# A change to a kernel

A Trainium2 kernel in Tile. Each change is traced through the code before it is run; then its result is given, and at the end why.

## The inputs

The reference program's inputs, by name, type and shape:

~~~text
x: float32 [1, 128, 256]
ctx_768: float32 [1, 12544, 192]
L0_xattn_Wq: float32 [256, 256]
L0_xattn_bq: float32 [256]
L0_xattn_Wk: float32 [192, 256]
L0_xattn_bk: float32 [256]
L0_xattn_Wv: float32 [192, 256]
L0_xattn_bv: float32 [256]
L0_xattn_W1: float32 [256, 512]
L0_xattn_b1: float32 [512]
L0_xattn_W2: float32 [512, 256]
L0_xattn_b2: float32 [256]
L0_attn_c_attn_w: float32 [256, 768]
L0_attn_c_attn_b: float32 [768]
L0_attn_c_proj_w: float32 [256, 256]
L0_attn_c_proj_b: float32 [256]
L0_ffn_Wg: float32 [256, 8]
L0_ffn_bg: float32 [8]
L0_ffn_W1: float32 [8, 256, 1024]
L0_ffn_b1: float32 [8, 1024]
L0_ffn_W2: float32 [8, 1024, 256]
L0_ffn_b2: float32 [8, 256]
L1_xattn_Wq: float32 [256, 1024]
L1_xattn_Wk: float32 [192, 1024]
L1_xattn_Wv: float32 [192, 1024]
L1_xattn_Wo: float32 [1024, 256]
L1_xattn_bo: float32 [256]
L1_attn_W: float32 [256, 256]
L1_ffn_router_kernel_DE: float32 [256, 8]
L1_ffn_kernel_gating_EDF: float32 [8, 256, 512]
L1_ffn_kernel_up_EDF: float32 [8, 256, 512]
L1_ffn_kernel_down_EFD: float32 [8, 512, 256]
~~~

## The kernel

This version passes the check below. Parts that the changes do not touch are left out, as marked.

~~~python
# ... lines 1 to 4 stand in the diff
from concourse.masks import make_identity
from concourse._compat import with_exitstack
F32 = mybir.dt.float32
AF = mybir.ActivationFunctionType
ALU = mybir.AluOpType
AX = mybir.AxisListType
P = 128
D = 256
C = 192
SK = 12544
# ... lines 15 to 20 stand in the diff
COL_BQ, COL_BK, COL_XB1, COL_AQK, COL_B1 = 0, 2, 4, 8, 12
COLS = 76
@with_exitstack
# ... lines 24 to 40 stand in the diff
        k, n = ap.shape
        t = pool.tile([P, k // P, n], F32, tag=tag or name, name=name)
        nc.sync.dma_start(t, ap.rearrange("(c p) n -> p c n", p=P))
        return t
    def context_weight(pool, name, ap):
        n = ap.shape[1]
        lo = pool.tile([P, n], F32, tag=name + "_lo", name=name + "_lo")
        hi = pool.tile([P, n], F32, tag=name + "_hi", name=name + "_hi")
        nc.sync.dma_start(lo, ap[0:P, :])
        nc.sync.dma_start(hi[0:64, :], ap[P:C, :])
        nc.sync.dma_start(hi[64:P, :], ap[P:C, :])
        return lo, hi
    ident = const.tile([P, P], F32, name="ident")
    make_identity(nc, ident)
    ones = const.tile([P, P], F32, name="ones")
    nc.gpsimd.memset(ones, 1.0)
    headmask = const.tile([P, 8], F32, name="headmask")
    nc.gpsimd.memset(headmask, 1.0)
    nc.gpsimd.affine_select(
        out=headmask, in_=headmask, compare_op=ALU.is_ge, fill=0.0, base=0,
        pattern=[[-16, 8]], channel_multiplier=1,
    )
    nc.gpsimd.affine_select(
# ... lines 64 to 69 stand in the diff
        out=causal, in_=causal, compare_op=ALU.is_ge, fill=-1e10, base=0,
        pattern=[[-1, P]], channel_multiplier=1,
    )
    rank = const.tile([P, NE], F32, name="rank")
    for e in range(NE):
        nc.gpsimd.memset(rank[:, e : e + 1], float(NE - e))
    eps = const.tile([P, 1], F32, name="eps")
    nc.gpsimd.memset(eps, EPS)
    rows = const.tile([1, ROWS], F32, name="rows")
    cols = const.tile([P, COLS], F32, name="cols")
    nc.sync.dma_start(cols, a["cols"])
    nc.sync.dma_start(rows, a["rows"])
    def add_row(ps, off, n, start=False, rows=rows):
        nc.tensor.matmul(ps, ones[0:1, :], rows[0:1, off : off + n], start=start, stop=True)
# ... lines 84 to 95 left out
    def transposed(pool, t, n, name, tag):
        tT = pool.tile([P, n, P], F32, tag=tag, name=name)
        for g in range(0, n, 4):
            m = min(4, n - g)
            pt = ps_t(f"{name}_ps{g}")
            for i in range(m):
                nc.tensor.transpose(pt[:, i * P : (i + 1) * P], t[:, (g + i) * P : (g + i + 1) * P], ident)
            nc.vector.tensor_copy(tT[:, g : g + m, :].rearrange("p c n -> p (c n)"), pt[:, : m * P])
        return tT
# ... lines 105 to 108 left out
    def block_diagonal(pool, qT, chunk, qbd):
        nc.vector.tensor_tensor(
            qbd[:, 8 * chunk : 8 * chunk + 8, :],
            qT.unsqueeze(1).to_broadcast([P, 8, P]),
            headmask.unsqueeze(2).to_broadcast([P, 8, P]),
            ALU.mult,
        )
    def normalised(pool, acc, hd, name):
        rden = small.tile([P, NH], F32, tag="rden", name=name + "_rden")
        nc.vector.reciprocal(rden, acc[:, :, hd])
        o = pool.tile([P, NH, hd], F32, tag="o", name=name)
        nc.vector.tensor_tensor(
# ... lines 121 to 257 stand in the diff
        pr = small.tile([P, NE], F32, tag="r_e", name=name + "_e")
        nc.scalar.activation(pr, logits, AF.Exp, bias=nmax)
        tot = small.tile([P, 1], F32, tag="r_tot", name=name + "_tot")
        nc.vector.tensor_reduce(tot, pr, AX.X, ALU.add)
        rtot = small.tile([P, 1], F32, tag="r_rtot", name=name + "_rtot")
        nc.vector.reciprocal(rtot, tot)
        prob = small.tile([P, NE], F32, tag="r_p", name=name + "_p")
        nc.vector.tensor_scalar(prob, pr, rtot, None, ALU.mult)
        best = []
        for i in range(2):
# ... lines 268 to 271 left out
            first = small.tile([P, 1], F32, tag=f"r_first{i}", name=f"{name}_first{i}")
# ... lines 273 to 280 left out
        return best
    def combined(best, ws, scale, name):
        w = small.tile([P, NE], F32, tag="r_w", name=name + "_w")
        nc.vector.tensor_scalar(w, best[0][1], ws[0], None, ALU.mult)
        w2 = small.tile([P, NE], F32, tag="r_w2", name=name + "_w2")
        nc.vector.scalar_tensor_tensor(w2, best[1][1], ws[1], w, ALU.mult, ALU.add)
        w3 = small.tile([P, NE], F32, tag="r_w3", name=name + "_w3")
# ... lines 288 to 308 stand in the diff
                    nc.tensor.matmul(
                        pq[:, :P], xwq[:, c, j * P : (j + 1) * P], xnT[:, c, :], start=(c == 0), stop=(c == 1)
                    )
                qT = work.tile([P, P], F32, tag="qT", name=f"x0_qT{j}", bufs=2)
# ... lines 313 to 323 stand in the diff
                for c in range(2):
                    nc.tensor.matmul(
# ... lines 326 to 332 stand in the diff
                    ALU.add, ALU.max,
                )
            py = ps_mm("x0_py")
            for f in range(4):
# ... lines 337 to 342 stand in the diff
            kT = work.tile([P, 2, P], F32, name="a0_kT")
            for j in range(4):
# ... lines 345 to 351 stand in the diff
                    qT = work.tile([P, P], F32, tag="qT", name=f"a0_qT{j}", bufs=2)
                    nc.vector.tensor_scalar(qT, pq[:, :P], b, 0.25, ALU.add, ALU.mult)
                    block_diagonal(work, qT, j, qbd)
                else:
# ... lines 356 to 362 stand in the diff
            nc.vector.tensor_copy(v[:, :, 0:16], pv[:, :D].rearrange("p (h d) -> p h d", d=16))
            acc = work.tile([P, NH, 17], F32, name="a0_acc")
            for g in range(2):
                st = ps_wide(f"a0_s{g}").rearrange("p a (b n) -> p (a b) n", n=P)
                for e in range(8):
                    nc.tensor.matmul(st[:, e, :], qbd[:, 8 * g + e, :], kT[:, g, :], start=True, stop=True)
                sm = work.tile([P, 8, P], F32, tag="sm", name=f"a0_sm{g}", bufs=2)
# ... lines 370 to 376 left out
                pT = transposed(work, p.rearrange("p e n -> p (e n)"), 8, f"a0_pT{g}", tag="apT")
                av = ps_mm(f"a0_av{g}")
# ... lines 379 to 384 left out
                )
            o = normalised(work, acc, 16, "a0_o")
            oT = transposed(work, o, 2, "a0_oT", tag="oT")
            py = ps_mm("a0_py")
            for c in range(2):
                nc.tensor.matmul(py[:, :D], oT[:, c, :], cpw[:, c, :], start=(c == 0), stop=False)
            add_row(py[:, :D], ROW_PROJ, D)
# ... lines 392 to 400 stand in the diff
            nc.tensor.matmul(pl[:, :NE], xnT[:, c, :], wg[:, c, :], start=(c == 0), stop=False)
        add_row(pl[:, :NE], ROW_BG, NE)
        best = router(pl[:, :NE], "f0")
        den = small.tile([P, 1], F32, tag="den", name="f0_den")
        nc.vector.tensor_scalar(den, best[0][0], best[1][0], 1e-6, ALU.add, ALU.add)
        rden = small.tile([P, 1], F32, tag="rden1", name="f0_rden")
# ... lines 407 to 419 stand in the diff
            nc.vector.tensor_tensor(hb, st, b1.unsqueeze(2).to_broadcast([P, 8, P]), ALU.add)
            hT = work.tile([P, 8, P], F32, tag="hT", name=f"f0_hT{e}")
# ... lines 422 to 440 stand in the diff
            for i in range(4):
# ... lines 442 to 462 stand in the diff
        xn, xnT = layernorm(x, "ln4")
        pc = ps_mm("a1_pc")
        for c in range(2):
            nc.tensor.matmul(pc[:, :D], ones, awT[:, c, :], start=(c == 0), stop=(c == 1))
        wsum = work.tile([P, D], F32, name="a1_wsum")
        nc.scalar.copy(wsum, pc[:, :D])
        ps = ps_mm("a1_ps")
# ... lines 470 to 485 left out
        vs = small.tile([P, 1], F32, tag="s_vs", name="a1_vs")
# ... lines 487 to 493 left out
        rs = small.tile([P, 1], F32, tag="s_rs", name="a1_rs")
# ... lines 495 to 506 left out
    with tc.tile_pool(name="l1f", bufs=2) as work:
        _, xnT = layernorm(x, "ln5")
# ... lines 509 to 513 left out
        nc.vector.tensor_tensor(dif, best[1][0], best[0][0], ALU.subtract)
        e2 = small.tile([P, 1], F32, tag="e2", name="f1_e2")
        nc.scalar.activation(e2, dif, AF.Exp)
        den = small.tile([P, 1], F32, tag="den", name="f1_den")
        nc.vector.tensor_scalar(den, e2, 1.0, None, ALU.add)
        rden = small.tile([P, 1], F32, tag="rden1", name="f1_rden")
# ... lines 520 to 536 stand in the diff
            fuse = work.tile([P, 4, P], F32, tag="fuse", name=f"f1_fuse{e}")
            nc.vector.tensor_tensor(fuse.rearrange("p f n -> p (f n)"), st[:, 1, :], act, ALU.mult)
            py = ps_mm(f"f1_py{e}")
            for f in range(4):
                nc.tensor.matmul(py[:, :D], fuse[:, f, :], wd[:, f, :], start=(f == 0), stop=(f == 3))
            y = xp.tile([P, D], F32, tag="x", name=f"x6_{e}")
# ... lines 543 to 587 left out
~~~

## The check

Each version is built for the chip and then run in the instruction-level simulator with its race detector on. The run must end, and the outputs must be finite and agree with the reference within bounds. A version can fail by a data race, a semaphore race, a deadlock, NaN or inf, wrong values, a read of memory that it has not written, or a refusal by the build. The simulator fills memory that was never written with NaN and refuses most reads of bytes that still belong to an earlier tile. Tile gives a tile its slot at its first write; tiles of one tag take their slots in the order in which the code first writes them, while other ready work may be reordered; a deadlock over slots is found when the kernel is built.

## Change 1, to the kernel above

~~~diff
--- before.py
+++ after.py
@@ -1,4 +1,4 @@
-from contextlib import ExitStack
+from contextlib import ExitStack, contextmanager
 import concourse.bass as bass
 import concourse.tile as tile
 from concourse import mybir
@@ -15,6 +15,8 @@
 NH = 16
 NE = 8
 KB = 512
+SB = 1024
+RING = 27
 EPS = 1e-5
 ROW_BV, ROW_XB2, ROW_AV, ROW_PROJ, ROW_BO, ROW_BG = 0, 256, 512, 768, 1024, 1280
 ROWS = 1288
@@ -24,17 +26,27 @@
 def perceiver(ctx: ExitStack, tc: tile.TileContext, a: dict, out: bass.AP):
     nc = tc.nc
     const = ctx.enter_context(tc.tile_pool(name="const", bufs=1))
-    ctxp = ctx.enter_context(tc.tile_pool(name="ctxp", bufs=1))
-    ffnw = ctx.enter_context(tc.tile_pool(name="ffnw", bufs=2))
+    ring = ctx.enter_context(tc.tile_pool(name="ring", bufs=RING))
     xp = ctx.enter_context(tc.tile_pool(name="xp", bufs=2))
     small = ctx.enter_context(tc.tile_pool(name="small", bufs=4))
-    psum = ctx.enter_context(tc.tile_pool(name="psum", bufs=2, space=bass.MemoryType.PSUM))
-    def ps_wide(name):
-        return psum.tile([P, 2, KB], F32, tag="wide", name=name)
-    def ps_t(name):
-        return psum.tile([P, KB], F32, tag="t", name=name)
-    def ps_mm(name):
-        return psum.tile([P, KB], F32, tag="mm", name=name)
+    banks = {}
+    @contextmanager
+    def psum_pool(name, w):
+        with tc.tile_pool(name=name, bufs=2, space=bass.MemoryType.PSUM) as pool:
+            banks["pool"], banks["w"] = pool, w
+            yield pool
+    def ps_s(name):
+        return banks["pool"].tile([P, 2, KB], F32, tag="s", name=name)
+    def ps_w(name):
+        return banks["pool"].tile([P, KB], F32, tag="w", name=name, bufs=banks["w"])
+    def slot(name):
+        return ring.tile([P, 2 * KB], F32, tag="p", name=name)
+    def slot_weight(name, ap):
+        k, n = ap.shape
+        t = slot(name)[:, : (k // P) * n].rearrange("p (c n) -> p c n", n=n)
+        nc.sync.dma_start(t, ap.rearrange("(c p) n -> p c n", p=P))
+        return t
+    ps_wide, ps_t, ps_mm = ps_s, ps_w, ps_w
     x = xp.tile([P, D], F32, tag="x", name="x0")
     nc.sync.dma_start(x, a["x"][0])
     def weight(pool, name, ap, tag=None):
@@ -64,6 +76,11 @@
         out=headmask, in_=headmask, compare_op=ALU.is_ge, fill=0.0, base=15,
         pattern=[[16, 8]], channel_multiplier=-1,
     )
+    parity = const.tile([P, 2], F32, name="parity")
+    for u in range(2):
+        nc.vector.tensor_reduce(
+            parity[:, u : u + 1], headmask.rearrange("p (i u) -> p u i", u=2)[:, u, :], AX.X, ALU.add
+        )
     causal = const.tile([P, P], F32, name="causal")
     nc.gpsimd.memset(causal, 0.0)
     nc.gpsimd.affine_select(
@@ -121,137 +138,67 @@
             o, acc[:, :, 0:hd], rden.unsqueeze(2).to_broadcast([P, NH, hd]), ALU.mult
         )
         return o.rearrange("p h d -> p (h d)")
-    NB = (SK + KB - 1) // KB
-    ctx_lo, ctx_hi = [], []
-    def load_context():
-        for i in range((NB + 1) // 2):
-            k0 = i * 2 * KB
-            w = min(2 * KB, SK - k0)
-            lo = ctxp.tile([P, w], F32, tag=f"ctx_lo{i}", name=f"ctx_lo{i}")
-            hi = ctxp.tile([P, min(KB, w)], F32, tag=f"ctx_hi{i}", name=f"ctx_hi{i}")
-            nc.sync.dma_start(lo, a["ctxT"][0:P, k0 : k0 + w])
-            for s in range(0, w, KB):
-                n = min(KB, w - s)
-                r = 64 * (s // KB)
-                nc.sync.dma_start(hi[r : r + 64, :n], a["ctxT"][P:C, k0 + s : k0 + s + n])
-            ctx_lo.append(lo)
-            ctx_hi.append(hi)
-    def cross_attention(work, name, hd, head_q, wk, wv, bk=None, bv=None):
-        hpc = P // hd
-        ppc = hpc // 2
-        npair = NH // 2
-        acc = work.tile([P, NH, hd + 1], F32, tag="acc", name=name + "_acc", bufs=1)
-        negmax = [
-            work.tile([P, NH], F32, tag=f"negmax{i}", name=f"{name}_negmax{i}", bufs=1) for i in range(2)
-        ]
-        steps = [(b, p) for b in range(NB) for p in range(npair)]
-        kvs, scores = {}, {}
-        def project(t):
-            b, pair = steps[t]
-            if pair % ppc:
-                return
-            j = pair // ppc
-            n = min(KB, SK - b * KB)
-            nk = n // P
-            lo = ctx_lo[b // 2][:, (b % 2) * KB : (b % 2) * KB + n]
-            r = 64 * (b % 2)
-            hi = ctx_hi[b // 2][r : r + 64, :n]
-            js = slice(j * P, (j + 1) * P)
-            pk = ps_mm(f"{name}_pk{b}_{j}")
-            nc.tensor.matmul(pk[:, :n], wk[0][:, js], lo, start=True, stop=False)
-            nc.tensor.matmul(pk[:, :n], wk[1][r : r + 64, js], hi, start=False, stop=True)
-            kT = work.tile([P, KB], F32, tag="kT", name=f"{name}_kT{b}_{j}", bufs=3)
-            if bk is None:
-                nc.scalar.copy(kT[:, :n], pk[:, :n])
-            else:
-                nc.scalar.activation(kT[:, :n], pk[:, :n], AF.Identity, bias=cols[:, bk + j : bk + j + 1])
-            pv = ps_mm(f"{name}_pv{b}_{j}")
-            for kc in range(nk):
+    NS = (SK + SB - 1) // SB
+    def load_context(pool, name, s, bufs):
+        k0 = s * SB
+        n = min(SB, SK - k0)
+        h = n // 2
+        lo = pool.tile([P, SB], F32, tag="ctx_lo", name=name + "_lo", bufs=bufs)
+        hi = pool.tile([P, SB // 2], F32, tag="ctx_hi", name=name + "_hi", bufs=bufs)
+        nc.sync.dma_start(lo[:, :n], a["ctxT"][0:P, k0 : k0 + n])
+        for r in range(2):
+            nc.sync.dma_start(
+                hi[64 * r : 64 * r + 64, :h], a["ctxT"][P:C, k0 + r * h : k0 + (r + 1) * h]
+            )
+        return lo, hi, h
+    def project_keys(name, wk, cx, j):
+        lo, hi, h = cx
+        ps = [ps_w(f"{name}_{r}") for r in range(2)]
+        js = slice(j * P, (j + 1) * P)
+        def tiled():
+            for r in range(2):
+                rs = slice(64 * r, 64 * r + 64)
+                nc.tensor.matmul(ps[r][:, :h], wk[1][rs, js], hi[rs, :h], start=True, stop=False)
+        def whole(r):
+            nc.tensor.matmul(ps[r][:, :h], wk[0][:, js], lo[:, r * h : (r + 1) * h], start=False, stop=True)
+        return ps, tiled, whole
+    def project_values(name, wv, cx, j):
+        lo, hi, h = cx
+        ps = [ps_w(f"{name}_{r}") for r in range(2)]
+        js = slice(j * P, (j + 1) * P)
+        def tiled():
+            for kc in range(h // P):
                 ks = slice(kc * P, (kc + 1) * P)
-                nc.tensor.matmul(pv[:, ks], lo[:, ks], wv[0][:, js], start=True, stop=False)
-                nc.tensor.matmul(pv[:, ks], hi[:, ks], wv[1][r : r + 64, js], start=False, stop=True)
-            v = work.tile([P, 4, hpc, hd + 1], F32, tag="v", name=f"{name}_v{b}_{j}", bufs=3)
-            nc.gpsimd.memset(v[:, :, :, hd : hd + 1], 1.0)
-            src = pv[:, :n].rearrange("p (k h d) -> p k h d", h=hpc, d=hd)
-            if bv is None:
-                nc.vector.tensor_copy(v[:, :nk, :, 0:hd], src)
-            else:
-                for kc in range(nk):
-                    nc.vector.tensor_tensor(
-                        v[:, kc, :, 0:hd], src[:, kc],
-                        bv[:, js].rearrange("p (h d) -> p h d", d=hd), ALU.add,
-                    )
-            kvs[b, j] = (kT, v)
-        def score(t):
-            b, pair = steps[t]
-            n = min(KB, SK - b * KB)
-            kT, _ = kvs[b, pair // ppc]
-            st = ps_wide(f"{name}_s{b}_{pair}")
-            for u in range(2):
-                q, r0, r1 = head_q(2 * pair + u)
-                nc.tensor.matmul(st[:, u, :n], q, kT[r0:r1, :n], start=True, stop=True)
-            scores[t] = st
-        def attend(t):
-            b, pair = steps[t]
-            n = min(KB, SK - b * KB)
-            nk = n // P
-            st = scores.pop(t)
-            _, v = kvs[b, pair // ppc]
-            hs = slice(2 * pair, 2 * pair + 2)
-            now, old = negmax[b % 2], negmax[1 - b % 2]
-            if b == 0:
-                nc.vector.tensor_reduce(now[:, hs], st[:, :, :n], AX.X, ALU.max, negate=True)
-            else:
-                mine = small.tile([P, 2], F32, tag="mine", name=f"{name}_mine{t}")
-                nc.vector.tensor_reduce(mine, st[:, :, :n], AX.X, ALU.max, negate=True)
-                nc.vector.tensor_tensor(now[:, hs], mine, old[:, hs], ALU.min)
-                fall = small.tile([P, 2], F32, tag="fall", name=f"{name}_fall{t}")
-                nc.vector.tensor_tensor(fall, now[:, hs], old[:, hs], ALU.subtract)
-                keep = small.tile([P, 2], F32, tag="keep", name=f"{name}_keep{t}")
-                nc.scalar.activation(keep, fall, AF.Exp)
-            p = work.tile([P, 2, KB], F32, tag="p", name=f"{name}_p{t}", bufs=2)
-            for u in range(2):
-                h = 2 * pair + u
-                nc.scalar.activation(p[:, u, :n], st[:, u, :n], AF.Exp, bias=now[:, h : h + 1])
-            av = ps_mm(f"{name}_av{t}")
-            for u in range(2):
-                pt = ps_t(f"{name}_pt{t}_{u}")
-                for kc in range(nk):
-                    ks = slice(kc * P, (kc + 1) * P)
-                    nc.tensor.transpose(pt[:, ks], p[:, u, ks], ident)
-                pT = work.tile([P, KB], F32, tag="pT", name=f"{name}_pT{t}_{u}", bufs=3)
-                if u == 0:
-                    nc.vector.tensor_copy(pT[:, :n], pt[:, :n])
-                else:
-                    nc.scalar.copy(pT[:, :n], pt[:, :n])
-                e = (2 * pair + u) % hpc
-                for kc in range(nk):
+                for r in range(2):
+                    rs = slice(64 * r, 64 * r + 64)
                     nc.tensor.matmul(
-                        av[:, u * (hd + 1) : (u + 1) * (hd + 1)],
-                        pT[:, kc * P : (kc + 1) * P], v[:, kc, e, :],
-                        start=(kc == 0), stop=(kc == nk - 1),
-                    )
-            if b == 0:
-                nc.vector.tensor_copy(
-                    acc[:, hs, :].rearrange("p h d -> p (h d)"), av[:, : 2 * (hd + 1)]
+                        ps[r][:, ks], hi[rs, ks], wv[1][rs, js], start=(kc == 0), stop=False,
+                        skip_group_check=True,
+                    )
+        def whole(r):
+            for kc in range(h // P):
+                nc.tensor.matmul(
+                    ps[r][:, kc * P : (kc + 1) * P], lo[:, r * h + kc * P : r * h + (kc + 1) * P],
+                    wv[0][:, js], start=False, stop=True, skip_group_check=True,
                 )
-            else:
-                for u in range(2):
-                    h = 2 * pair + u
-                    nc.vector.scalar_tensor_tensor(
-                        acc[:, h, :], acc[:, h, :], keep[:, u : u + 1],
-                        av[:, u * (hd + 1) : (u + 1) * (hd + 1)], ALU.mult, ALU.add,
-                    )
-        project(0)
-        project(1)
-        score(0)
-        for t in range(len(steps)):
-            if t + 2 < len(steps):
-                project(t + 2)
-            if t + 1 < len(steps):
-                score(t + 1)
-            attend(t)
-        return acc
+        return ps, tiled, whole
+    def turned(name, src):
+        pt = ps_w(name)
+        m = src.shape[1]
+        for i in range(m):
+            nc.tensor.transpose(pt[:, i * P : (i + 1) * P], src[:, i, :], ident)
+        return pt[:, : m * P].rearrange("p (m q) -> p m q", q=P)
+    def diagonal(dst, negm):
+        _, m, n, _ = dst.shape
+        nc.vector.tensor_tensor(
+            dst, ident.unsqueeze(1).unsqueeze(1).to_broadcast([P, m, n, P]),
+            negm.rearrange("p (a u) -> p a u", a=m).unsqueeze(3).to_broadcast([P, m, n, P]), ALU.mult,
+        )
+    def evacuated(i, dst, src):
+        if i:
+            nc.scalar.copy(dst, src)
+        else:
+            nc.vector.tensor_copy(dst, src)
     def router(logits, name):
         nmax = small.tile([P, 1], F32, tag="r_nmax", name=name + "_nmax")
         nc.vector.tensor_reduce(nmax, logits, AX.X, ALU.max, negate=True)
@@ -288,21 +235,35 @@
         nc.vector.tensor_scalar(w3, w2, scale, None, ALU.mult)
         return w3
     with tc.tile_pool(name="l0w", bufs=1) as lw:
-        xwq = weight(lw, "xwq", a["L0_xattn_Wq"])
+        xwq = slot_weight("xwq", a["L0_xattn_Wq"])
         xwk = context_weight(lw, "xwk", a["L0_xattn_Wk"])
         xwv = context_weight(lw, "xwv", a["L0_xattn_Wv"])
-        load_context()
-        xw1 = weight(lw, "xw1", a["L0_xattn_W1"])
-        xw2 = weight(lw, "xw2", a["L0_xattn_W2"])
-        caw = weight(lw, "caw", a["L0_attn_c_attn_w"])
-        cpw = weight(lw, "cpw", a["L0_attn_c_proj_w"])
-        with tc.tile_pool(name="l0x", bufs=1) as work:
+        with psum_pool("ps0", 3) as pp, tc.tile_pool(name="l0x", bufs=1) as work:
+            AHEAD, LAG = 4, 13
+            NV = 6
+            sbs = [(j, s) for j in range(2) for s in range(NS)]
+            groups = [(m, g) for m, (j, s) in enumerate(sbs) for g in range(min(SB, SK - s * SB) // 256)]
+            per_octet = len(groups) // 2
+            first = [t % per_octet % 10 == 0 for t in range(len(groups))]
+            last = [t + 1 == len(groups) or first[t + 1] for t in range(len(groups))]
+            range_of, start_of = [], []
+            for t in range(len(groups)):
+                if first[t]:
+                    start_of.append(t)
+                range_of.append(len(start_of) - 1)
+            kTs, ps, mx, spreads, os, deferred = {}, {}, {}, {}, {}, {}
+            vs = [work.tile([P, 8, 152], F32, name=f"x0_v{i}") for i in range(NV)]
+            for v in vs:
+                nc.gpsimd.memset(v, 1.0)
+            acc = [work.tile([P, 2, 4, 17], F32, name=f"x0_acc{j}") for j in range(2)]
+            negmax = [[work.tile([P, 8], F32, name=f"x0_negmax{j}_{i}") for i in range(2)] for j in range(2)]
+            ctxs = {}
             _, xnT = layernorm(x, "ln0")
             pb = ps_mm("bvb_ps")
             add_row(pb[:, :D], ROW_BV, D, start=True)
             bvb = work.tile([P, D], F32, name="bvb")
             nc.vector.tensor_copy(bvb, pb[:, :D])
-            qbd = work.tile([P, NH, P], F32, tag="qbd", name="x0_qbd")
+            qz = work.tile([P, 2, 2, P], F32, name="x0_qz")
             for j in range(2):
                 pq = ps_mm(f"x0_pq{j}")
                 for c in range(2):
@@ -313,11 +274,198 @@
                 nc.vector.tensor_scalar(
                     qT, pq[:, :P], cols[:, COL_BQ + j : COL_BQ + j + 1], 0.25, ALU.add, ALU.mult
                 )
-                block_diagonal(work, qT, j, qbd)
-            acc = cross_attention(
-                work, "x0", 16, lambda h: (qbd[:, h, :], 0, P), xwk, xwv, bk=COL_BK, bv=bvb
-            )
-            o = normalised(work, acc, 16, "x0_o")
+                for u in range(2):
+                    nc.vector.tensor_scalar(qz[:, j, u, :], qT, parity[:, u : u + 1], None, ALU.mult)
+            def pieces(t):
+                if t >= len(groups):
+                    return []
+                m, g = groups[t]
+                j, s = sbs[m]
+                if g == 0:
+                    ctxs[m] = load_context(work, f"x0_ctx{m}", s, 2)
+                    kTs[m] = work.tile([P, SB], F32, tag="kT", name=f"x0_kT{m}", bufs=3)
+                lo, hi, h = ctxs[m]
+                v = vs[m % NV]
+                bias = cols[:, COL_BK + j : COL_BK + j + 1]
+                work_of = {"k": ([], [], []), "v": ([], [], [])}
+                def keys_out(r, src):
+                    nc.vector.tensor_scalar(kTs[m][:, r * h : (r + 1) * h], src[:, :h], bias, None, ALU.add)
+                def values_out(r, src):
+                    n = h // P
+                    nc.vector.tensor_copy(
+                        v[:, r * n : (r + 1) * n, 0:136].rearrange("p k (h d) -> p k h d", d=17)[:, :, :, 0:16],
+                        src[:, :h].rearrange("p (k h d) -> p k h d", h=8, d=16),
+                    )
+                def first_half(kind, make, w, evacuate):
+                    unit = make(f"x0_{kind}{m}", w, ctxs[m], j)
+                    tiled, whole, out = work_of[kind]
+                    tiled.append(unit[1])
+                    whole.append(lambda: unit[2](0))
+                    out.append(lambda: evacuate(0, unit[0][0]))
+                    deferred[m, kind] = lambda: unit[2](1), lambda: evacuate(1, unit[0][1])
+                def second_half(kind):
+                    for part, f in zip(work_of[kind][1:], deferred.pop((m, kind))):
+                        part.append(f)
+                short = s == NS - 1
+                if g == 0:
+                    first_half("k", project_keys, xwk, keys_out)
+                if g == 1 or short:
+                    second_half("k")
+                if g == 2 or short:
+                    first_half("v", project_values, xwv, values_out)
+                if g == 3 or short:
+                    second_half("v")
+                return [f for kind in "kv" for part in work_of[kind] for f in part]
+            def scores(t):
+                m, g = groups[t]
+                st = [ps_s(f"x0_s{t}_{k}") for k in range(2)]
+                for c in range(2):
+                    ks = slice((2 * g + c) * P, (2 * g + c + 1) * P)
+                    for i in range(4):
+                        rs = slice(32 * i, 32 * i + 32)
+                        nc.tensor.matmul(
+                            st[i // 2][:, i % 2, 256 * c : 256 * c + 256], kTs[m][rs, ks],
+                            qz[rs, sbs[m][0]].rearrange("p u q -> p (u q)"), start=True, stop=True,
+                        )
+                return st
+            def maxima(t, st):
+                if first[t]:
+                    return
+                b = range_of[t]
+                if t == start_of[b] + 1:
+                    mx[b] = work.tile([P, 2, 2, KB], F32, tag="mx", name=f"x0_mx{b}")
+                    old = [p.rearrange("p (a n) -> p a n", a=2) for p in ps[t - 1]]
+                else:
+                    old = [mx[b][:, k] for k in range(2)]
+                for k in range(2):
+                    nc.vector.tensor_tensor(mx[b][:, k], st[k], old[k], ALU.max)
+                if last[t]:
+                    nc.vector.tensor_tensor(
+                        mx[b][:, :, :, 0:256], mx[b][:, :, :, 0:256], mx[b][:, :, :, 256:512], ALU.max
+                    )
+            def copies(t, st):
+                ps[t] = [slot(f"x0_p{t}_{k}") for k in range(2)]
+                for k in range(2):
+                    nc.scalar.copy(ps[t][k], st[k].rearrange("p a n -> p (a n)"))
+            def range_maximum(b):
+                j = b // (len(start_of) // 2)
+                now, old = negmax[j][b % 2], negmax[j][1 - b % 2]
+                fresh = b % (len(start_of) // 2) == 0
+                for k in range(2):
+                    hs = slice(4 * k, 4 * k + 4)
+                    pt = ps_w(f"x0_mt{b}_{k}")
+                    for i in range(2):
+                        for u in range(2):
+                            e = 2 * i + u
+                            nc.tensor.transpose(
+                                pt[:, e * P : (e + 1) * P], mx[b][:, k, i, u * P : (u + 1) * P], ident
+                            )
+                    view = pt.rearrange("p (m q) -> p m q", q=P)
+                    if fresh:
+                        nc.vector.tensor_reduce(now[:, hs], view, AX.X, ALU.max, negate=True)
+                    else:
+                        mine = small.tile([P, 4], F32, tag="mine", name=f"x0_mine{b}_{k}")
+                        nc.vector.tensor_reduce(mine, view, AX.X, ALU.max, negate=True)
+                        nc.vector.tensor_tensor(now[:, hs], mine, old[:, hs], ALU.min)
+                    diagonal(mx[b][:, k, :, 256:512].rearrange("p a (u q) -> p a u q", q=P), now[:, hs])
+                if fresh:
+                    return None
+                fall = small.tile([P, 8], F32, tag="fall", name=f"x0_fall{b}")
+                nc.vector.tensor_tensor(fall, now, old, ALU.subtract)
+                keep = small.tile([P, 8], F32, tag="keep", name=f"x0_keep{b}")
+                nc.scalar.activation(keep, fall, AF.Exp)
+                return keep
+            def range_spread(b):
+                spreads[b] = work.tile([P, 2, 2, 256], F32, tag="spread", name=f"x0_spread{b}", bufs=2)
+                for k in range(2):
+                    pb = ps_w(f"x0_mb{b}_{k}")
+                    nc.tensor.matmul(pb, ones, mx[b][:, k, :, 256:512], start=True, stop=True)
+                    nc.scalar.copy(spreads[b][:, k].rearrange("p a n -> p (a n)"), pb)
+            def shifted(t):
+                for k in range(2):
+                    p = ps[t][k].rearrange("p (a c n) -> p a c n", a=2, c=2)
+                    nc.gpsimd.tensor_tensor(
+                        p, p, spreads[range_of[t]][:, k].unsqueeze(2).to_broadcast([P, 2, 2, 256]), ALU.add
+                    )
+            def exponents(t):
+                for k in range(2):
+                    nc.scalar.activation(ps[t][k], ps[t][k], AF.Exp)
+            def attend(t):
+                m, g = groups[t]
+                b = range_of[t]
+                if first[t]:
+                    os[b] = pp.tile([P, KB], F32, tag="o", name=f"x0_o{b}", bufs=1)
+                p = ps.pop(t)
+                v = vs[m % NV]
+                for c in range(2):
+                    for u in range(2):
+                        for i in range(4):
+                            n0 = KB * (i % 2) + 256 * c + P * u
+                            nc.tensor.matmul(
+                                os[b][32 * i : 32 * i + 32, u * P : (u + 1) * P],
+                                v[:, 2 * g + c, 17 * (2 * i + u) : 17 * (2 * i + u) + 32],
+                                p[i // 2][:, n0 : n0 + P],
+                                start=(first[t] and c == 0 and u == 0), stop=(last[t] and c == 1),
+                                skip_group_check=True,
+                            )
+            def collected(b):
+                oT = work.tile([P, 2, P], F32, tag="oT", name=f"x0_oT{b}", bufs=1)
+                nc.vector.tensor_copy(oT.rearrange("p u q -> p (u q)"), os.pop(b)[:, 0:256])
+                return oT
+            def gather(b, oT, keep):
+                pt = turned(f"x0_ot{b}", oT)
+                src = pt.rearrange("p u (i d) -> p u i d", i=4)[:, :, :, 0:17]
+                dst = acc[b // (len(start_of) // 2)]
+                if keep is None:
+                    nc.vector.tensor_copy(dst, src)
+                    return
+                kview = keep.rearrange("p (i u) -> p u i", u=2).unsqueeze(3).to_broadcast([P, 2, 4, 17])
+                nc.gpsimd.tensor_tensor(dst, dst, kview, ALU.mult)
+                nc.vector.tensor_tensor(dst, dst, src, ALU.add)
+            with tc.manual_schedule():
+                for t in range(AHEAD):
+                    for f in pieces(t):
+                        f()
+                keeps = {}
+                for t in range(len(groups) + LAG):
+                    live = t < len(groups)
+                    if t >= LAG:
+                        attend(t - LAG)
+                        if last[t - LAG]:
+                            oT = collected(range_of[t - LAG])
+                    st = scores(t) if live else None
+                    if live:
+                        copies(t, st)
+                        maxima(t, st)
+                    chain = 1 <= t <= len(groups) and last[t - 1]
+                    if chain:
+                        b = range_of[t - 1]
+                        keeps[b] = range_maximum(b)
+                    for f in pieces(t + AHEAD):
+                        f()
+                    if t >= LAG and last[t - LAG]:
+                        gather(range_of[t - LAG], oT, keeps.pop(range_of[t - LAG]))
+                    if chain:
+                        range_spread(b)
+                    if 0 <= t - LAG + 2 < len(groups):
+                        shifted(t - LAG + 2)
+                    if 0 <= t - LAG + 1 < len(groups):
+                        exponents(t - LAG + 1)
+            xw1 = slot_weight("xw1", a["L0_xattn_W1"])
+            xw2 = slot_weight("xw2", a["L0_xattn_W2"])
+            caw = [slot_weight(f"caw{c}", a["L0_attn_c_attn_w"][c * P : (c + 1) * P]) for c in range(2)]
+            cpw = slot_weight("cpw", a["L0_attn_c_proj_w"])
+            om = work.tile([P, D], F32, name="x0_om")
+            for j in range(2):
+                rden = small.tile([P, 8], F32, tag="rden", name=f"x0_rden{j}")
+                rview = rden.rearrange("p (u i) -> p u i", u=2)
+                nc.vector.reciprocal(rview, acc[j][:, :, :, 16])
+                nc.vector.tensor_tensor(
+                    om[:, j * P : (j + 1) * P].rearrange("p (i u d) -> p u i d", u=2, d=16),
+                    acc[j][:, :, :, 0:16], rview.unsqueeze(3).to_broadcast([P, 2, 4, 16]), ALU.mult,
+                )
+            o = work.tile([P, D], F32, name="x0_o")
+            nc.vector.tensor_tensor(o, om, bvb, ALU.add)
             oT = transposed(work, o, 2, "x0_oT", tag="oT")
             ph = ps_mm("x0_ph")
             for f in range(4):
@@ -326,7 +474,7 @@
                         ph[:, f * P : (f + 1) * P], xw1[:, c, f * P : (f + 1) * P], oT[:, c, :],
                         start=(c == 0), stop=(c == 1),
                     )
-            hT = work.tile([P, 4, P], F32, name="x0_hT")
+            hT = slot("x0_hT")[:, :KB].rearrange("p (f n) -> p f n", n=P)
             for f in range(4):
                 nc.vector.tensor_scalar(
                     hT[:, f, :], ph[:, f * P : (f + 1) * P], cols[:, COL_XB1 + f : COL_XB1 + f + 1], 0.0,
@@ -337,6 +485,7 @@
                 nc.tensor.matmul(py[:, :D], hT[:, f, :], xw2[:, f, :], start=(f == 0), stop=False)
             add_row(py[:, :D], ROW_XB2, D)
             x = residual(x, py[:, :D], "x1")
+        ctx.enter_context(psum_pool("ps1", 4))
         with tc.tile_pool(name="l0a", bufs=1) as work:
             _, xnT = layernorm(x, "ln1")
             qbd = work.tile([P, NH, P], F32, tag="qbd", name="a0_qbd")
@@ -345,7 +494,7 @@
                 pq = ps_mm(f"a0_pq{j}")
                 for c in range(2):
                     nc.tensor.matmul(
-                        pq[:, :P], caw[:, c, j * P : (j + 1) * P], xnT[:, c, :], start=(c == 0), stop=(c == 1)
+                        pq[:, :P], caw[c][:, 0, j * P : (j + 1) * P], xnT[:, c, :], start=(c == 0), stop=(c == 1)
                     )
                 b = cols[:, COL_AQK + j : COL_AQK + j + 1]
                 if j < 2:
@@ -356,7 +505,7 @@
                     nc.scalar.activation(kT[:, j - 2, :], pq[:, :P], AF.Identity, bias=b)
             pv = ps_mm("a0_pv")
             for c in range(2):
-                nc.tensor.matmul(pv[:, :D], xnT[:, c, :], caw[:, c, 2 * D : 3 * D], start=(c == 0), stop=False)
+                nc.tensor.matmul(pv[:, :D], xnT[:, c, :], caw[c][:, 0, 2 * D : 3 * D], start=(c == 0), stop=False)
             add_row(pv[:, :D], ROW_AV, D)
             v = work.tile([P, NH, 17], F32, name="a0_v")
             nc.gpsimd.memset(v[:, :, 16:17], 1.0)
@@ -392,9 +541,12 @@
             x = residual(x, py[:, :D], "x2")
     lw = ctx.enter_context(tc.tile_pool(name="l1w", bufs=1))
     wg = weight(lw, "wg", a["L0_ffn_Wg"])
+    awT = weight(lw, "awT", a["L1_attn_WT"])
+    wr = weight(lw, "wr", a["L1_ffn_router_kernel_DE"])
     with tc.tile_pool(name="l0f", bufs=2) as work:
-        b2 = work.tile([1, NE * D], F32, name="f0_b2", bufs=1)
-        nc.sync.dma_start(b2, a["L0_ffn_b2"].rearrange("(o e) d -> o (e d)", o=1))
+        b2s = [slot(f"f0_b2_{i}")[0:1, :] for i in range(2)]
+        for i in range(2):
+            nc.sync.dma_start(b2s[i], a["L0_ffn_b2"][4 * i : 4 * i + 4].rearrange("(o e) d -> o (e d)", o=1))
         _, xnT = layernorm(x, "ln2")
         pl = ps_mm("f0_pl")
         for c in range(2):
@@ -407,13 +559,13 @@
         nc.vector.reciprocal(rden, den)
         we = combined(best, (best[0][0], best[1][0]), rden, "f0")
         for e in range(NE):
-            w1 = weight(ffnw, f"f0_w1_{e}", a["L0_ffn_W1"][e], tag="w1")
-            w2 = weight(ffnw, f"f0_w2_{e}", a["L0_ffn_W2"][e], tag="w2")
+            w1 = [slot_weight(f"f0_w1_{e}_{c}", a["L0_ffn_W1"][e, c * P : (c + 1) * P]) for c in range(2)]
+            w2 = [slot_weight(f"f0_w2_{e}_{c}", a["L0_ffn_W2"][e, c * 512 : (c + 1) * 512]) for c in range(2)]
             st = ps_wide(f"f0_h{e}").rearrange("p a (b n) -> p (a b) n", n=P)
             for f in range(8):
                 for c in range(2):
                     nc.tensor.matmul(
-                        st[:, f, :], w1[:, c, f * P : (f + 1) * P], xnT[:, c, :], start=(c == 0), stop=(c == 1)
+                        st[:, f, :], w1[c][:, 0, f * P : (f + 1) * P], xnT[:, c, :], start=(c == 0), stop=(c == 1)
                     )
             hb = work.tile([P, 8, P], F32, tag="hb", name=f"f0_hb{e}")
             b1 = cols[:, COL_B1 + 8 * e : COL_B1 + 8 * e + 8]
@@ -422,19 +574,20 @@
             nc.scalar.activation(hT, hb, AF.Gelu_apprx_tanh)
             py = ps_mm(f"f0_py{e}")
             for f in range(8):
-                nc.tensor.matmul(py[:, :D], hT[:, f, :], w2[:, f, :], start=(f == 0), stop=False)
-            add_row(py[:, :D], e * D, D, rows=b2)
+                nc.tensor.matmul(py[:, :D], hT[:, f, :], w2[f // 4][:, f % 4, :], start=(f == 0), stop=False)
+            add_row(py[:, :D], (e % 4) * D, D, rows=b2s[e // 4])
             y = xp.tile([P, D], F32, tag="x", name=f"x3_{e}")
             nc.vector.scalar_tensor_tensor(y, py[:, :D], we[:, e : e + 1], x, ALU.mult, ALU.add)
             x = y
-    ywq = weight(lw, "ywq", a["L1_xattn_Wq"])
-    ywk = context_weight(lw, "ywk", a["L1_xattn_Wk"])
-    ywv = context_weight(lw, "ywv", a["L1_xattn_Wv"])
-    ywo = weight(lw, "ywo", a["L1_xattn_Wo"])
-    awT = weight(lw, "awT", a["L1_attn_WT"])
-    wr = weight(lw, "wr", a["L1_ffn_router_kernel_DE"])
     with tc.tile_pool(name="l1x", bufs=1) as work:
+        ywk = context_weight(work, "ywk", a["L1_xattn_Wk"])
+        ywv = context_weight(work, "ywv", a["L1_xattn_Wv"])
+        PASSES, LAG = NH // 2, NS + 1
+        periods = [(j, s) for j in range(PASSES) for s in range(NS)]
+        NP = len(periods)
+        ctxs, kTs, vs, ps, mx, sums, spreads, os = {}, {}, {}, {}, {}, {}, {}, {}
         _, xnT = layernorm(x, "ln3")
+        ywq = [slot_weight(f"ywq{c}", a["L1_xattn_Wq"][c * P : (c + 1) * P]) for c in range(2)]
         qT = work.tile([P, 8, P], F32, name="x1_qT")
         for g in range(2):
             pq = ps_mm(f"x1_pq{g}")
@@ -442,21 +595,195 @@
                 j = 4 * g + i
                 for c in range(2):
                     nc.tensor.matmul(
-                        pq[:, i * P : (i + 1) * P], ywq[:, c, j * P : (j + 1) * P], xnT[:, c, :],
+                        pq[:, i * P : (i + 1) * P], ywq[c][:, 0, j * P : (j + 1) * P], xnT[:, c, :],
                         start=(c == 0), stop=(c == 1),
                     )
             nc.vector.tensor_scalar(
                 qT[:, 4 * g : 4 * g + 4, :].rearrange("p j n -> p (j n)"), pq, 0.125, None, ALU.mult
             )
-        def head_q(h):
-            r = 64 * (h % 2)
-            return qT[r : r + 64, h // 2, :], r, r + 64
-        acc = cross_attention(work, "x1", 64, head_q, ywk, ywv)
-        o = normalised(work, acc, 64, "x1_o")
-        oT = transposed(work, o, 8, "x1_oT", tag="oT")
+        oT = work.tile([P, 8, P], F32, name="x1_oT")
+        def tiles_of(s):
+            n = min(SB, SK - s * SB) // P
+            return [(0, 4), (4, 4)] if n == 8 else [(0, n)]
+        def context(t):
+            ctxs[t] = load_context(work, f"x1_ctx{t}", (t + 1) % NS, 2)
+        def keys(t):
+            j, s = periods[t]
+            kTs[t] = work.tile([P, SB], F32, tag="kT", name=f"x1_kT{t}", bufs=2)
+            cx = ctxs[t - 1]
+            h = cx[2]
+            pk, tiled, whole = project_keys(f"x1_k{t}", ywk, cx, j)
+            def out(r):
+                dst = kTs[t][:, r * h : (r + 1) * h]
+                if r:
+                    nc.scalar.copy(dst, pk[r][:, :h])
+                else:
+                    nc.vector.tensor_copy(dst, pk[r][:, :h])
+            return tiled, whole, out
+        def values(t):
+            j, s = periods[t]
+            vs[t] = work.tile([P, 8, P], F32, tag="v", name=f"x1_v{t}", bufs=3)
+            cx = ctxs[t + LAG - 2]
+            n = cx[2] // P
+            pv, tiled, whole = project_values(f"x1_v{t}", ywv, cx, j)
+            def out(r):
+                nc.scalar.copy(
+                    vs[t][:, r * n : (r + 1) * n, :].rearrange("p k d -> p (k d)"), pv[r][:, : n * P]
+                )
+            return tiled, whole, out
+        def scores(t):
+            j, s = periods[t]
+            sts = []
+            for i, (c0, n) in enumerate(tiles_of(s)):
+                st = ps_s(f"x1_s{t}_{i}")
+                for c in range(n):
+                    ks = slice((c0 + c) * P, (c0 + c + 1) * P)
+                    for u in range(2):
+                        rs = slice(64 * u, 64 * u + 64)
+                        nc.tensor.matmul(
+                            st[:, u, c * P : (c + 1) * P], kTs[t][rs, ks], qT[rs, j, :], start=True, stop=True
+                        )
+                sts.append(st[:, :, : n * P])
+            return sts
+        def scores_kept(p, n):
+            return p.rearrange("p (a n) -> p a n", a=2)[:, :, : n * P]
+        def copies(t, sts):
+            ps[t] = []
+            for i, st in enumerate(sts):
+                p = slot(f"x1_p{t}_{i}")
+                nc.scalar.copy(scores_kept(p, st.shape[2] // P), st)
+                ps[t].append(p)
+        def maxima(t, sts):
+            j, s = periods[t]
+            for i, st in enumerate(sts):
+                n = st.shape[2] // P
+                if s == 0 and i == 0:
+                    mx[j] = work.tile([P, 2, KB], F32, tag="mx", name=f"x1_mx{j}")
+                    continue
+                old = scores_kept(ps[t][0], 4) if s == 0 and i == 1 else mx[j][:, :, : n * P]
+                nc.vector.tensor_tensor(mx[j][:, :, : n * P], st, old, ALU.max)
+            if s == NS - 1:
+                for w in (256, 128):
+                    nc.vector.tensor_tensor(mx[j][:, :, :w], mx[j][:, :, :w], mx[j][:, :, w : 2 * w], ALU.max)
+        def pass_maximum(j):
+            pt = turned(f"x1_mt{j}", mx[j][:, :, 0:P])
+            negm = small.tile([P, 2], F32, tag="negm", name=f"x1_negm{j}")
+            nc.vector.tensor_reduce(negm, pt, AX.X, ALU.max, negate=True)
+            diagonal(mx[j][:, :, P : 2 * P].unsqueeze(2), negm)
+        def pass_spread(j):
+            spreads[j] = work.tile([P, 2, P], F32, tag="spread", name=f"x1_spread{j}", bufs=2)
+            pb = ps_w(f"x1_mb{j}")
+            nc.tensor.matmul(pb[:, : 2 * P], ones, mx[j][:, :, P : 2 * P], start=True, stop=True)
+            nc.scalar.copy(spreads[j].rearrange("p u q -> p (u q)"), pb[:, : 2 * P])
+        def shifted(t):
+            j, s = periods[t]
+            for p, (c0, n) in zip(ps[t], tiles_of(s)):
+                v = p.rearrange("p (a c q) -> p a c q", a=2, q=P)[:, :, :n, :]
+                nc.gpsimd.tensor_tensor(
+                    v, v, spreads[j].unsqueeze(2).to_broadcast([P, 2, n, P]), ALU.add
+                )
+        def exponents(t):
+            j, s = periods[t]
+            for p, (c0, n) in zip(ps[t], tiles_of(s)):
+                v = scores_kept(p, n)
+                nc.scalar.activation(v, v, AF.Exp)
+        def attend(t):
+            j, s = periods[t]
+            o = ps_w(f"x1_o{t}")
+            total = sum(n for c0, n in tiles_of(s))
+            for p, (c0, n) in zip(ps[t], tiles_of(s)):
+                for c in range(n):
+                    for u in range(2):
+                        us = slice(64 * u, 64 * u + 64)
+                        n0 = KB * u + c * P
+                        nc.tensor.matmul(
+                            o[us, 0:P], vs[t][:, c0 + c, us], p[:, n0 : n0 + P], start=(c0 + c == 0),
+                            stop=(c0 + c == total - 1), skip_group_check=True,
+                        )
+            return o
+        def added(t, o):
+            j, s = periods[t]
+            for i, (p, (c0, n)) in enumerate(zip(ps[t], tiles_of(s))):
+                v = scores_kept(p, n)
+                if s == 0 and i == 0:
+                    sums[j] = work.tile([P, 2, KB], F32, tag="sums", name=f"x1_sums{j}", bufs=2)
+                    continue
+                dst = sums[j][:, :, : n * P]
+                old = scores_kept(ps[t][0], 4) if s == 0 else dst
+                nc.vector.tensor_tensor(dst, v, old, ALU.add)
+            if s == 0:
+                os[j] = work.tile([P, P], F32, tag="o", name=f"x1_oacc{j}", bufs=2)
+                nc.vector.tensor_copy(os[j], o[:, 0:P])
+            else:
+                nc.vector.tensor_tensor(os[j], o[:, 0:P], os[j], ALU.add)
+            del ps[t]
+        def pass_end(j):
+            pd = ps_w(f"x1_den{j}")
+            for c in range(4):
+                for u in range(2):
+                    nc.tensor.matmul(
+                        pd[64 * u : 64 * u + 64, 0:P], ones[:, 0:64], sums[j][:, u, c * P : (c + 1) * P],
+                        start=(c == 0), stop=(c == 3), skip_group_check=True,
+                    )
+            rden = work.tile([P, P], F32, tag="rd", name=f"x1_rden{j}")
+            nc.vector.reciprocal(rden, pd[:, 0:P])
+            nc.vector.tensor_tensor(oT[:, j, :], os[j], rden, ALU.mult)
+        with tc.manual_schedule():
+            context(-1)
+            tiled, whole, evict = keys(0)
+            tiled()
+            for r in range(2):
+                whole(r)
+            for r in range(2):
+                evict(r)
+            for t in range(NP + LAG + 1):
+                before, live = t - LAG, t < NP
+                o = attend(before) if 0 <= before < NP else None
+                if before > 0 and before % NS == 0:
+                    pass_end(before // NS - 1)
+                sts = scores(t) if live else None
+                if t + 1 < NP or 0 <= t - LAG + 2 < NP:
+                    context(t)
+                units = [keys(t + 1)] if t + 1 < NP else []
+                nk = len(units)
+                if 0 <= t - LAG + 2 < NP:
+                    units.append(values(t - LAG + 2))
+                for u in units:
+                    u[0]()
+                if live:
+                    copies(t, sts)
+                if o is not None:
+                    added(before, o)
+                if live:
+                    maxima(t, sts)
+                for u in units[:nk]:
+                    u[1](0)
+                    u[1](1)
+                for u in units[:nk]:
+                    u[2](0)
+                end = live and periods[t][1] == NS - 1
+                if end:
+                    for u in units[:nk]:
+                        u[2](1)
+                    pass_maximum(periods[t][0])
+                for u in units[nk:]:
+                    u[1](0)
+                    u[1](1)
+                if end:
+                    pass_spread(periods[t][0])
+                if 0 <= t - LAG + 1 < NP:
+                    shifted(t - LAG + 1)
+                    exponents(t - LAG + 1)
+                for u in units[:nk]:
+                    if not end:
+                        u[2](1)
+                for u in units[nk:]:
+                    u[2](0)
+                    u[2](1)
+        ywo = [slot_weight(f"ywo{i}", a["L1_xattn_Wo"][512 * i : 512 * i + 512]) for i in range(2)]
         py = ps_mm("x1_py")
         for j in range(8):
-            nc.tensor.matmul(py[:, :D], oT[:, j, :], ywo[:, j, :], start=(j == 0), stop=False)
+            nc.tensor.matmul(py[:, :D], oT[:, j, :], ywo[j // 4][:, j % 4, :], start=(j == 0), stop=False)
         add_row(py[:, :D], ROW_BO, D)
         x = residual(x, py[:, :D], "x4")
     with tc.tile_pool(name="l1a", bufs=1) as work:
@@ -520,17 +847,15 @@
         nc.vector.reciprocal(rden, den)
         we = combined(best, (1.0, e2), rden, "f1")
         for e in range(NE):
-            gu = ffnw.tile([P, 2, 2, 512], F32, tag="w1", name=f"f1_gu{e}")
-            nc.sync.dma_start(gu[:, 0], a["L1_ffn_kernel_gating_EDF"][e].rearrange("(c p) f -> p c f", p=P))
-            nc.sync.dma_start(gu[:, 1], a["L1_ffn_kernel_up_EDF"][e].rearrange("(c p) f -> p c f", p=P))
-            wd = weight(ffnw, f"f1_wd{e}", a["L1_ffn_kernel_down_EFD"][e], tag="w2")
+            gu = [slot_weight(f"f1_{k}{e}", a[f"L1_ffn_kernel_{k}_EDF"][e]) for k in ("gating", "up")]
+            wd = slot_weight(f"f1_wd{e}", a["L1_ffn_kernel_down_EFD"][e])
             st = ps_wide(f"f1_h{e}")
             for i in range(2):
                 for f in range(4):
                     fs = slice(f * P, (f + 1) * P)
                     for c in range(2):
                         nc.tensor.matmul(
-                            st[:, i, fs], gu[:, i, c, fs], xnT[:, c, :], start=(c == 0), stop=(c == 1)
+                            st[:, i, fs], gu[i][:, c, fs], xnT[:, c, :], start=(c == 0), stop=(c == 1)
                         )
             act = work.tile([P, 512], F32, tag="act", name=f"f1_act{e}")
             nc.scalar.activation(act, st[:, 0, :], AF.Silu)
~~~

### Trace

**Step 1, the hunks in order.**
- Imports, SB=1024, RING=27.
- Pools `ctxp` and `ffnw` go. `ring` comes (27 slots of 4 KiB, tag "p"), with PSUM pools by phase (tags "s", "w").
- `parity` [P,2] from `headmask`.
- `cross_attention` goes. `load_context`, `project_keys`, `project_values`, `turned` and `diagonal` come.
- L0 cross attention: tags kT, mx, spread, oT, six `x0_v` tiles, PSUM "o", and a manual schedule over 98 groups.
- Weights of L0 attention and both FFNs move into ring slots.
- L1 cross attention: 104 periods, LAG 14, tags kT, v, mx, sums, o, rd.

**Step 2, PSUM banks.** `ps0`: "s" is 2×2, "w" is 3, "o" is 1, together 8. `ps1`: 4+4 = 8. `ps0` leaves with its `with` before `ps1` enters. `ps1` is entered inside `l0w` and outlives it, but one is PSUM and the other SBUF.

**Step 3, SBUF.** In the L0 phase the ring takes 110592 bytes, const 7136, `l0w` 4096. `l0x` takes 29184 (v) + 1088 + 128 + 12288 (context) + 1024 + 2048 + 1024 + 12288 (kT) + 8192 (mx) + 8192 (spread) + 3072 = 78528. The sum is 200352 against about 208 KiB, which the Trainium skill's SBUF page leaves usable. `xp` and `small` must fit in about 12,500; `layernorm` is left out, so the total cannot be formed. Some risk stays.

**Step 4, weight shapes.** A slot holds 1024 floats. xw1 is 2·512, xw2 4·256, each caw half 768, FFN halves 1024, gating and up 2·512, wd 4·256. The two b2 slots hold 4·256, and `(e % 4) * D` stays below 1024. All fit.

**Step 5, projections.** Do the two row tiles share a bank? `ps[r]` gives r=0 and r=1 separate banks. `whole(r)` uses all rows and follows in order on one queue; the TensorE page says MATMULs start and complete in program order. For values, `start=(kc == 0)` clears the bank's bits once, later columns find them clear and overwrite, then `whole` adds. This is the PSUM page's permitted idiom for disjoint columns. For the last superblock n=256 and h=128, one trip; halves still line up in `hi`.

**Step 6, L0 pieces.** `deferred[m, kind] = lambda: ..., lambda: ...` is a pair, zipped onto `whole` and `out`. Each superblock has 4 groups, the thirteenth has 1, so an octet has 49 and ranges are 10,10,10,10,9. `pieces(t)` runs in iteration t−4, so keys precede `scores(t)`. Values for superblock start T are first written in iteration T−2; with a short block among the five before, the old tile's last `attend` is ten or more groups earlier in effect: T−17+12 = T−5. `NV` = 6 suffices. kT with three slots: the third-last block's final scores are at T−6 at worst, the write at T−4.

**Step 7, L0 scores and maxima.** Row tile i writes `st[i // 2][:, i % 2, ...]`, four different banks. `qz` zeroes the other head of each 32-row pair, so u selects head 2i+u. The first group of a range is skipped, and the next reads `ps[t - 1]`, still unshifted because `shifted` runs 11 iterations after its group. At the last group the two c halves are folded into columns 0:256; 256:512 is free for the diagonal. `ones` times the diagonal spreads −max to every partition. Spread b is made at start+10 (or +9) and first used at start+11.

**Step 8, L0 attend.** The slice is 17·7+32 = 151 ≤ 152, and all of v was set to 1.0, so the unused output rows are finite. `start` on c=0,u=0 clears each quadrant separately; u=1 overwrites clear columns. Could quadrant i+1's start erase quadrant i? The PSUM page limits the clearing to the quadrants written. `collected` comes before the next range's first `attend`, so one "o" bank serves. `keep` is exp(oldmax−newmax), right for rescaling; column 16 carries the denominator, and bvb added after normalising is exact since weights sum to one.

**Step 9, L0 slots.** `attend(t-13)` precedes `copies(t)`, so 12 groups plus two tiles is 26 of 27. For "w", only one tile (half r=1) is held across an iteration; transposes and spreads use the other two from the free pool.

**Step 10, L1 ring slots.** Before `copies(t)` periods t−14..t−1 hold 25+2 = 27, yet `added(t-14)`, a last reader, is written after `copies(t)`. Is that a cycle? `copies` is on ScalarE and `added` on VectorE. `added` needs `attend(t-14)`, written first in the iteration, and exponents from the one before; nothing of `copies(t)`. Ready work on another engine may go ahead, so the slots free, and periods t−13..t fit exactly in 27. A builder taking slots in strict global order would refuse it.

**Step 11, L1 "w" slots.** o, k0, k1, v0 fill four; v1 waits for `added`, and where `pass_end` runs, v0 waits, earlier, for its reciprocal. Both are VectorE work with nothing later on TensorE before them. At a pass end the keys are evicted before `turned`. No cycle, with the same reliance on engine independence.

**Step 12, L1 values.** `values(t')` uses superblock (t'+13)%13 = t'%13; keys use (t+1)%13. For s=12 only 2 chunks are written and read, through `scores_kept` and `[:, :, :n, :]`. `sums` starts at s=0 from both tiles. `pass_end(7)` comes at t = 118, before = 104, in range since the loop ends at 118. Column tiles of 64 start their own quadrants.

**Step 13, operands.** GpSimd touches only `ps` slots, `spreads`, `acc` and `keep`, all SBUF. Every VectorE instruction with a PSUM input has one. Matmul starts at 32i, 96 included, are allowed by the TensorE page.

**Step 14, weighing.** No wrong index, stale read or bank conflict was found. The riskiest new access is the L1 `copies(t)` into a full ring; it closes with `nc.vector.tensor_tensor(dst, v, old, ALU.add)` in `added`, on another engine with all inputs earlier. Remaining doubts are the builder's slot order and the incomplete SBUF sum. The version is expected to pass.

Verdict before the run: it passes the check (chance of passing: 75 in 100).

### Result

The version passed the check. It also gave the right result on a Trainium2 chip.

## Why change 1 passed

A near version deadlocked:

~~~text
DeadlockException: Deadlock detected!
Tile x0_ctx14_lo_2336 (needed by I-2338, InstDMACopy from kernel.py::148) is waiting for a slot of tag 'ctx_lo' of pool 'l0x' (bufs=2); all of that tag's slots are held by x0_ctx12_lo_2079, x0_ctx13_lo_2137.
Tile x0_v12_1_2088 (needed by I-2092, InstMatmult from kernel.py::174) is waiting for a slot of tag 'w' of pool 'ps0' (bufs=3); all of that tag's slots are held by x0_k12_0_2085, x0_k12_1_2086, x0_v12_0_2087.
If the tiles on a line above must be live at the same time, raise bufs= for their tag or give some of them another tag.
  line 911, in kernel: with tile.TileContext(nc) as tc:
~~~

From that version to this one (the hunks that bear on the fault; 3 others are left out):

~~~diff
--- before.py
+++ after.py
@@ -288,5 +288,5 @@
                 v = vs[m % NV]
                 bias = cols[:, COL_BK + j : COL_BK + j + 1]
-                tiled, whole, out = [], [], []
+                work_of = {"k": ([], [], []), "v": ([], [], [])}
                 def keys_out(r, src):
                     nc.vector.tensor_scalar(kTs[m][:, r * h : (r + 1) * h], src[:, :h], bias, None, ALU.add)
@@ -299,4 +299,5 @@
                 def first_half(kind, make, w, evacuate):
                     unit = make(f"x0_{kind}{m}", w, ctxs[m], j)
+                    tiled, whole, out = work_of[kind]
                     tiled.append(unit[1])
                     whole.append(lambda: unit[2](0))
@@ -316,5 +316,5 @@
                 if g == 3 or short:
                     second_half("v")
-                return tiled, whole, out
+                return [f for kind in "kv" for part in work_of[kind] for f in part]
             def scores(t):
                 m, g = groups[t]
@@ -443,7 +442,6 @@
                         b = range_of[t - 1]
                         keeps[b] = range_maximum(b)
-                    for part in pieces(t + AHEAD):
-                        for f in part:
-                            f()
+                    for f in pieces(t + AHEAD):
+                        f()
                     if t >= LAG and last[t - LAG]:
                         gather(range_of[t - LAG], oT, keeps.pop(range_of[t - LAG]))
~~~

The tightest place is the short superblock. SK=12544 leaves 256 keys for `s == NS - 1`, so one call of `pieces` makes both a key pair and a value pair through `ps_w`: four tiles of tag "w", whose `bufs` is 3.

The line that keeps this right is `return [f for kind in "kv" for part in work_of[kind] for f in part]`. It runs the keys' `tiled`, `whole` and `out` first, so both key tiles are evacuated by work written before the first value matmul.

The near version pooled both kinds in `tiled, whole, out = [], [], []` and ran part by part. Both `tiled` functions then came before any `whole`. The message shows the result: `x0_v12_1` waits for "w" while `x0_k12_0`, `x0_k12_1` and `x0_v12_0` hold all three slots. The key tiles could only be freed by `keys_out`, which needs `whole` matmuls placed after the blocked matmul on TensorE. Superblock 12 is the short one of the first half.

The `ctx_lo` line is likely a consequence: `x0_ctx12_lo` is still needed by the stuck projections. The rule, a tile waits for a free slot of its tag, comes from the message. The other kernel passed in the simulator and was right on the chip.

The trace in hindsight. The deciding place was not examined: step 9 settled "w" with "only one tile (half r=1) is held across an iteration", which holds, but did not count the four tiles inside the short superblock's one call.

Step 6 is false in "ten or more groups earlier": the old tile's last group is T−18, its `attend` runs at T−5, and the new write at T−2 is three iterations later.

Step 13 is false in "GpSimd touches only": it also runs `nc.gpsimd.memset(v, 1.0)`, still SBUF.

The result settles step 3's space doubt, which rested on the left-out `layernorm`, and the slot-order doubts of steps 10 and 11.

To carry over. When work is split into pieces that share a small PSUM tag, count the tiles taken in the shortest trip, where several pieces fall into one call, and, if they exceed its `bufs`, check that enough slots are freed by work not placed behind the write that waits for them.
